# A change to a kernel

A Trainium2 kernel in Tile. Each change is traced through the code before it is run; then its result is given, and at the end why.

## The inputs

From the reference program:

~~~python
kernel_name = 'mk_adj_preln_d4_adj_64_d51e58'
~~~

The reference program's inputs, by name, type and shape:

~~~text
x: float32 [16, 1024, 64]
adj: float32 [16, 1024, 1024]
nodemask: bool [16, 1024]
L0_gnn_kernel: float32 [64, 64]
L1_gnn_W: float32 [64, 256]
L1_gnn_b: float32 [64]
L2_gnn_W1: float32 [64, 128]
L2_gnn_b1: float32 [128]
L2_gnn_W2: float32 [128, 64]
L2_gnn_b2: float32 [64]
L3_gnn_weight: float32 [64, 64]
L3_gnn_bias: float32 [64]
~~~

## The kernel

This version passes the check below. Parts that the changes do not touch are left out, as marked.

~~~python
import heapq
from contextlib import ExitStack
import numpy as np
import concourse.bass as bass
import concourse.tile as tile
from concourse import mybir
from concourse.bass import ds
from concourse.masks import make_identity
F32 = mybir.dt.float32
F16 = mybir.dt.float16
BF16 = mybir.dt.bfloat16
F8 = mybir.dt.float8e4
I32 = mybir.dt.int32
U32 = mybir.dt.uint32
# ... lines 15 to 19 left out
P = 128
N = 1024
T = N // P
HT = T // 2
F = 64
H = 128
K = 16
TG = 2
E = 8
C = 16
ROWS = (1024, 976, 848, 640, 452, 280, 160, 86, 42, 26, 16, 10, 8, 6, 4)
DILATED = 16
WIDTHS = ((0, 5, 8, 2), (5, 8, 4, 0))
# ... lines 33 to 39 stand in the diff
PASSES = 3
PERIOD = 474.0
LATER = dict(
    graph=-2909.0, rank=-1697.0, lists=-2440.0, table=-1118.0, layer1=688.0, sort=610.0, out=2073.0
)
# ... lines 45 to 49 left out
def rows_of(s):
    return [min(P, r - s * P) for r in ROWS if r > s * P]
def packed():
    parts = [(r, s, k) for s in range(T) for k, r in enumerate(rows_of(s)) if r < P]
    out = []
    for r, s, k in sorted(parts, reverse=True):
        for g in out:
            at = sum(x[3] for x in g)
            if at + r <= P:
                g.append((s, k, at, r))
                break
        else:
            out.append([(s, k, 0, r)])
    return out
# ... lines 64 to 69 left out
def over_features(v):
    return v.unsqueeze(2).to_broadcast([v.shape[0], v.shape[1], F])
# ... lines 72 to 78 left out
def over_tiles(v):
    return v.unsqueeze(1).to_broadcast([v.shape[0], T, v.shape[1]])
def _sizes(side, known):
    axes, inside = [], None
    for word in side.replace("(", " ( ").replace(")", " ) ").split():
        if word == "(":
            inside = []
        elif word == ")":
            axes.append(inside)
            inside = None
        elif inside is None:
            axes.append([word])
        else:
            inside.append(word)
    return axes
def rearranged(shape, pattern, known):
    left, right = (_sizes(x, known) for x in pattern.split("->"))
    known = dict(known)
# ... lines 97 to 101 left out
class Noted:
    def __init__(self, base, shape, make, dtype=None):
        self.base, self.shape, self.make = base, tuple(shape), make
        self.dtype = dtype or base.dtype
    def view(self, shape, f, dtype=None):
# ... lines 107 to 112 left out
        shape = np.broadcast_to(np.int8(0), self.shape)[key].shape
        return self.view(shape, lambda t: t[key])
    def rearrange(self, pattern, **known):
        shape = rearranged(self.shape, pattern, known)
        return self.view(shape, lambda t: t.rearrange(pattern, **known))
    def unsqueeze(self, axis):
        shape = self.shape[:axis] + (1,) + self.shape[axis:]
        return self.view(shape, lambda t: t.unsqueeze(axis))
    def to_broadcast(self, shape):
        return self.view(shape, lambda t: t.to_broadcast(shape))
# ... lines 123 to 125 left out
    def __init__(self, dtype, psum=False, room=None, loose=False):
        self.dtype, self.psum, self.room, self.loose = dtype, psum, room, loose
        self.tile, self.writers, self.readers, self.users = None, [], [], []
class PlanPool:
    def __init__(self, plan, pool, bufs, psum):
        self.plan, self.pool, self.bufs, self.psum = plan, pool, bufs, psum
        self.rooms = {}
    def tile(self, shape, dtype, name, tag=None, bufs=None):
        tag = tag or name
        bufs = bufs or self.bufs
        room = self.rooms.setdefault(tag, [])
        base = Base(dtype, self.psum, (room, len(room), bufs))
        room.append(base)
        def make():
            if base.tile is None:
                base.tile = self.pool.tile(list(shape), dtype, name=name, tag=tag, bufs=bufs)
            return base.tile
        return Noted(base, shape, make)
# ... lines 144 to 147 left out
class Plan:
# ... lines 149 to 154 left out
    def fixed(self, tile, dtype, loose=False):
        base = Base(dtype, loose=loose)
        return Noted(base, tile.shape, lambda: tile)
    def note(self, engine, op, args, kw):
        s = Step()
        s.at, s.engine, s.f, s.args, s.kw = len(self.steps), engine, op, args, kw
# ... lines 161 to 167 left out
        after = {}
# ... lines 169 to 173 left out
        for x in outs:
# ... lines 175 to 181 left out
            if b.room and not b.users:
                room, n, bufs = b.room
# ... lines 184 to 199 left out
        s.after = list(after.items())
        self.steps.append(s)
    def listed(self, links, want):
        left, ready = [0] * len(self.steps), [0.0] * len(self.steps)
        start, done = [0.0] * len(self.steps), []
        for after in links:
# ... lines 206 to 213 left out
        while len(done) < len(self.steps):
            best = None
            for e, at in enumerate(free):
                while wait[e] and wait[e][0][0] <= at:
# ... lines 218 to 233 left out
    def order(self):
        steps = self.steps
        on, back = ([[] for _ in steps] for _ in range(2))
        alone = [0.0] * len(steps)
# ... lines 238 to 248 left out
        want = [alone[s.at] + s.batch * PERIOD + LATER[s.stage] for s in steps]
        best = None
        for n in range(PASSES):
            start, done = self.listed(on, want)
            length = max(t + s.cost + s.land for t, s in zip(start, steps))
            if best is None or length < best[0]:
# ... lines 255 to 262 left out
    def issue(self):
        def real(x):
            return x.make() if isinstance(x, Noted) else x
        for s in self.order():
            f = getattr(getattr(self.nc, s.engine), s.f)
            f(*[real(x) for x in s.args], **{k: real(x) for k, x in s.kw.items()})
class PlanEngine:
    def __init__(self, plan, name):
        self.plan, self.name = plan, name
    def __getattr__(self, op):
        return lambda *args, **kw: self.plan.note(self.name, op, args, kw)
def cost(engine, op, out, ins, kw):
# ... lines 275 to 277 left out
    narrow = all(x.dtype in (BF16, F16) for x in wide)
# ... lines 279 to 283 left out
    if engine == "tensor":
# ... lines 285 to 287 left out
        if any(getattr(x, "dtype", None) in (BF16, F16) for x in (*wide, *kw.values())):
            return max(0.06, n * 0.28e-3), 0.25
        return max(0.1, n * 2.1e-3), 0.25
    if engine == "scalar":
        pointers = sum(isinstance(kw.get(x), Noted) for x in ("scale", "bias"))
        more = 0.15 if kw.get("accum_out") is not None else 0.0
        return 0.09 + 0.84e-3 * n + (0.0, 0.053, 0.187)[pointers] + more, 0.1
# ... lines 295 to 302 left out
    if op == "tensor_tensor" and narrow and not psum and n < N:
        return 0.067 + 0.7e-3 * n, 0.1
    if op == "tensor_tensor_scan":
        n = 2 * n
    return 0.067 + 1.045e-3 * n, 0.1
# ... lines 308 to 316 stand in the diff
        self.tc, self.nc, self.ins, self.out = tc, tc.nc, ins, out
        self.B = ins["x"].shape[0]
    def constants(self, pool, work, psum):
        nc, ins = self.nc, self.ins
        ident = pool.tile([P, P], F32, name="ident")
        make_identity(nc, ident)
        ident_bf = pool.tile([P, P], BF16, name="ident_bf")
        nc.vector.tensor_copy(ident_bf, ident)
        off_diag = pool.tile([P, P], BF16, name="off_diag")
        nc.vector.tensor_scalar(off_diag, ident, -1.0, 1.0, ALU.mult, ALU.add)
        self.ident, self.ident_bf, self.off_diag = ident, ident_bf, off_diag
# ... lines 328 to 339 left out
        wbd = pool.tile([P, 6, P], F32, name="wbd")
        nc.vector.memset(wbd, 0.0)
        for n, w in ((0, ins["L0_gnn_kernel"]), (5, ins["L3_gnn_weight"])):
            nc.sync.dma_start(out=wbd[0:F, n, 0:F], in_=w)
            nc.scalar.dma_start(out=wbd[F:P, n, F:P], in_=w)
# ... lines 345 to 349 left out
        for k in range(4):
            ps = psum.tile([P, F], F32, name="ps", tag="tr")
            nc.tensor.transpose(ps, wd[:, k].rearrange("o h f -> o (h f)"), ident[0:F, 0:F])
            nc.vector.tensor_copy(wbd[0:F, 1 + k, 0:F], ps[0:F])
            nc.vector.tensor_copy(wbd[F:P, 1 + k, F:P], ps[F:P])
        self.wbd = wbd
# ... lines 356 to 364 left out
        self.bias = {}
        for name in ("L1_gnn_b", "L2_gnn_b2", "L3_gnn_bias"):
            t = pool.tile([P, F], F32, name=f"bias_{name}")
            nc.sync.dma_start(
                out=t, in_=ins[name].rearrange("(o f) -> o f", o=1).to_broadcast([P, F])
# ... lines 370 to 376 stand in the diff
            for n in range(3):
                part = work.tile([1, F], BF16, name=f"bias_part{n}")
                nc.vector.tensor_copy(part, rest)
                nc.sync.dma_start(out=t[n : n + 1, :], in_=part)
                if n < 2:
# ... lines 382 to 385 left out
        rows = self.B * T
        m8 = work.tile([rows, P], ins["nodemask"].dtype, name="m8")
        nc.sync.dma_start(out=m8, in_=ins["nodemask"].rearrange("b (t p) -> (b t) p", p=P))
        mf = work.tile([rows, P], F32, name="mf")
        nc.vector.tensor_copy(mf, m8)
        ps = psum.tile([P, rows], F32, name="ps_m", tag="tr")
        nc.tensor.transpose(ps, mf, ident[0:rows, 0:rows])
        self.mask = pool.tile([P, rows], F32, name="mask")
# ... lines 394 to 397 left out
        self.over = pool.tile([P, rows], F32, name="over")
    def counted(self, pool, work, name, shape, pattern, base=0, step=0, dtype=F32):
# ... lines 400 to 405 left out
        out = pool.tile([P, *shape], dtype, name=name)
# ... lines 407 to 409 left out
    def sorted_constants(self, pool, work, psum):
# ... lines 411 to 415 left out
        self.ones8 = pool.tile([P, E], F32, name="ones8")
        nc.vector.memset(self.ones8, 1.0)
        self.ones8_bf = pool.tile([P, E], BF16, name="ones8_bf")
# ... lines 419 to 421 left out
        self.numbers = pool.tile([P, N + E], F16, name="numbers")
# ... lines 423 to 425 left out
        nc.vector.memset(self.numbers[:, N : N + E], 4.0 * N)
# ... lines 427 to 433 left out
        ps = psum.tile([w, P], F32, name="kvt", tag="tr")
# ... lines 435 to 437 left out
        self.before = pool.tile([w, w], BF16, name="before")
        nc.vector.tensor_scalar(self.before, kv[0:w, :], kvt, None, ALU.is_lt)
        d = self.counted(work, work, "col_past", [3 * P], [[1, 3 * P]], base=-P, step=-1)
        self.shift = pool.tile([P, 3 * P], F32, name="shift")
        nc.vector.tensor_scalar(self.shift, d, 0.0, None, ALU.is_equal)
        node = self.counted(work, work, "node_of", [HT, 2], [[P, HT], [HT * P, 2]], step=1)
# ... lines 444 to 449 left out
        place = self.counted(work, work, "place_of", [T], [[P, T]], step=1)
# ... lines 451 to 469 left out
        self.big = pool.tile([P, F], F32, name="big")
        nc.vector.memset(self.big, BIG)
        self.rows = [pool.tile([P, N + E], F32, name=f"row{n}") for n in range(ROW_BUFS)]
# ... lines 473 to 480 left out
    def pool(self, ctx, name, bufs, space=None):
        kw = {} if space is None else {"space": space}
# ... lines 483 to 490 left out
        def pool(what, bufs, space=None):
# ... lines 492 to 496 left out
        self.ps_tr = pool("ps_tr", 2, PSUM)
# ... lines 498 to 502 left out
    def feat(self, name, tag, bufs):
        if self.phase:
            tag, bufs = name, FAST_BUFS[self.phase][name]
# ... lines 506 to 508 left out
    def activations(self, name):
        return self.feat(name, "act", 3)
    def factor(self, name="factor"):
        return self.feat(name, "factor", 4)
# ... lines 513 to 526 left out
        nc.scalar.activation(sd, var, AF.Sqrt, bias=self.eps, scale=1.0 / F)
# ... lines 528 to 534 left out
    def product(self, at, u, plus_self):
        nc = self.nc
        ps = self.ps_prod.tile([P, HT * P], F32, name="prod")
        for j in range(T):
            for h in range(2):
                rows = ps[h * F : (h + 1) * F, :]
# ... lines 541 to 555 left out
    def times(self, ps, ft, n, start=True, stop=True, one_group=False):
        for q in range(HT):
            self.nc.tensor.matmul(
                ps[:, 2 * q : 2 * q + 2, :],
                lhsT=ft[:, q * P : (q + 1) * P],
                rhs=self.wbd[:, n, :],
                start=start and (q == 0 or not one_group),
                stop=stop and (q == HT - 1 or not one_group),
            )
    def node_major(self, ft):
        ps = self.ps_node.tile([P, T, F], F32, name="node")
# ... lines 567 to 571 left out
    def feature_major(self, x):
        ps = self.ps_node.tile([P, HT * P], F32, name="featm", tag="node")
        for q in range(HT):
            pair = x[:, 2 * q : 2 * q + 2, :].rearrange("p h f -> p (h f)")
# ... lines 576 to 579 left out
    def sorted_slots(self, cur, n, inner, other, p=1):
        nc = self.nc
        while p < n:
            k = p
            while k >= 1:
# ... lines 585 to 587 left out
                lo = 0 if k == p else k * inner
# ... lines 589 to 616 left out
        at = self.p_at.tile([P, T, N], F32, name="at")
# ... lines 618 to 634 left out
                    ps = self.ps_tr.tile([P, HT, P], F32, name="tr", tag="tr")
# ... lines 636 to 676 left out
    def neighbours(self, nbs, rems, over, key_all=None):
        nc = self.nc
        first = self.p_small.tile([P, T, K], F32, name="first")
# ... lines 680 to 700 left out
        idx = self.p_small.tile([P, T, K], U32, name="idx")
# ... lines 702 to 704 left out
        count = self.p_small.tile([P, T], F32, name="count")
        nc.vector.tensor_reduce(count, valid[:, :, 0 : K - 1], AX.X, ALU.add)
        weights = self.p_small.tile([P, T, K], F32, name="weights")
# ... lines 708 to 712 left out
    def quantiles(self, h, idx, weights, table):
        nc = self.nc
        agg = self.activations("agg")
        for g in range(T // TG):
# ... lines 717 to 719 left out
            av = a.rearrange("p (t k f) -> p t k f", t=TG, f=F)
# ... lines 721 to 748 left out
    def marked(self, pool, name, flags, n):
# ... lines 750 to 755 left out
        for at in range(0, width, 8):
# ... lines 757 to 766 left out
        many = pool.tile([1, 1], I32, name=f"{name}_many")
# ... lines 768 to 772 left out
        ps = psum.tile([1, n], F32, name=f"{name}_any", tag="tr")
        nc.tensor.matmul(ps, lhsT=self.ones, rhs=over, start=True, stop=True)
# ... lines 775 to 777 left out
    def sort_all(self, h, key_all, over, agg):
        nc, tc = self.nc, self.tc
        with tc.tile_pool(name="all", bufs=1) as pool:
            table = self.p_dram.tile([F, N], F32, name="table_f")
            ht = self.feature_major(h)
# ... lines 783 to 792 left out
            where, many = self.marked(pool, "slots", flags, T)
            many = nc.values_load(many[0:1, 0:1], min_val=0, max_val=T)
            with tc.For_i(0, many) as i:
                s = nc.values_load(where[0:1, ds(i, 1)], min_val=0, max_val=T - 1)
                near = pool.tile([P, N], F32, name="near")
# ... lines 798 to 801 left out
                count = pool.tile([P, 1], F32, name="count_n")
                nc.vector.tensor_reduce(count, near, AX.X, ALU.add)
                nc.vector.tensor_scalar(count, count, -1.0, None, ALU.add)
                weights = pool.tile([P, N], F32, name="weights_n")
# ... lines 806 to 809 left out
                for c in range(0, F, CG):
                    a = pool.tile([P, CG * N], F32, name="all_a")
                    b = pool.tile([P, CG * N], F32, name="all_b")
                    rows = [x.rearrange("p (c n) -> p c n", n=N) for x in (a, b)]
# ... lines 814 to 829 left out
    def redo(self):
        nc, tc = self.nc, self.tc
        with ExitStack() as ctx:
# ... lines 833 to 839 left out
            where, many = self.marked(pool, "batches", batch, self.B)
            many = nc.values_load(many[0:1, 0:1], min_val=0, max_val=self.B)
# ... lines 842 to 852 left out
        def pool(what, bufs, space=None):
# ... lines 854 to 858 left out
        self.p_lists = pool("lists", 2)
# ... lines 860 to 863 left out
        self.ps_tr = pool("ps_tr", 2, PSUM)
        self.ps = pool("ps", 1, PSUM)
# ... lines 866 to 869 left out
    def bank(self, kind, shape=(P, T, F)):
        return self.ps.tile(shape, F32, name=kind, tag="node" if self.phase == "_0" else kind)
    def fast_graph(self, b):
        nc = self.nc
        at = self.p_at.tile([P, T, N], F8, name="at")
# ... lines 875 to 884 left out
            ps = self.ps_tr.tile([P, T, P], BF16, name="tr")
# ... lines 886 to 895 left out
    def by_degree(self, b, n1, found):
# ... lines 897 to 901 left out
        nc.vector.tensor_tensor(
            hot,
            cls.unsqueeze(2).to_broadcast([P, T, C]),
            over_tiles(self.classes),
# ... lines 906 to 909 left out
        tb_ps = self.ps_tr.tile([P, HT * P], F32, name="tb", tag="tr")[0:w, 0:P]
        nc.tensor.matmul(tb_ps, lhsT=hot_flat, rhs=self.ones_bf, start=True, stop=True)
        tb = p.tile([w, P], BF16, name="tb_sb")
        nc.scalar.copy(tb, tb_ps)
        ps = self.ps_tr.tile([P, HT * P], F32, name="ranks", tag="tr")
        flat = ps[:, 0:w]
        ps = flat.rearrange("p (s c) -> p s c", s=T)
# ... lines 917 to 923 left out
        nc.vector.tensor_tensor(
            ge,
            rank.unsqueeze(2).to_broadcast([P, T, T + 1]),
            over_tiles(self.starts),
# ... lines 928 to 933 left out
        place = p.tile([P, T], F16, name="place")
        nc.vector.scalar_tensor_tensor(place, nth, -float(P), rank, ALU.mult, ALU.add)
        there = self.p_lists.tile([P, T, P], F16, name="there", bufs=1)
        nc.vector.tensor_tensor(
            there,
            over_tiles(self.numbers[:, 0:P]),
            place.unsqueeze(2).to_broadcast([P, T, P]),
# ... lines 941 to 943 left out
        nc.vector.tensor_scalar(pay[:, :, 0:E], found, float(N), None, ALU.min)
        nc.scalar.copy(pay[:, :, E], n1)
        nc.scalar.copy(pay[:, :, E + 1 : PAY], self.given[:, b * T : (b + 1) * T, :])
        moved = self.p_lists.tile([P, T, T, PAY], F16, name="moved", bufs=1)
        for s in range(T):
            nc.vector.tensor_tensor(
                moved[:, s],
                pay[:, s, :].unsqueeze(1).to_broadcast([P, T, PAY]),
                tile_hot[:, s, :].unsqueeze(2).to_broadcast([P, T, PAY]),
                ALU.mult,
            )
        ps = self.ps_tr.tile([P, HT * P], F32, name="sorted", tag="tr")
        ps = ps[:, 0 : T * PAY].rearrange("p (s c) -> p s c", s=T)
        for s in range(T):
            nc.tensor.matmul(
                ps.rearrange("p s c -> p (s c)"),
                lhsT=there[:, s, :],
                rhs=moved[:, s].rearrange("p s c -> p (s c)"),
# ... lines 962 to 968 stand in the diff
        nc.scalar.copy(meta, ps[:, :, E:PAY].rearrange("p s c -> p c s"))
        return near, meta
    def dilated(self, b, near, meta):
        nc = self.nc
        p = self.p_small
        node = meta[:, 1, :]
        over = self.overs[b]
        at_row = p.tile([P, 1], U32, name="at_row")
        nc.vector.tensor_scalar(at_row, node[:, 0:1], float(b * N), None, ALU.add)
# ... lines 978 to 987 left out
        past = self.p_lists.tile([P, N + E], BF16, name="past", bufs=1)
        nc.vector.scalar_tensor_tensor(
            past, self.numbers, near[:, 0, E - 1 : E], high, ALU.is_gt, ALU.mult
        )
        more = p.tile([P, E], U32, name="more")
        nc.vector.max_index(out=more, in_max=self.ones8_bf, in_values=past)
        nc.vector.tensor_scalar(near[:, 1, :], more, float(N), None, ALU.min)
        ones = p.tile([P, T + 1, E], F32, name="ones_found")
        nc.vector.tensor_scalar(ones, near, float(N), None, ALU.is_lt)
        many = p.tile([P, T + 1], F32, name="many")
        nc.vector.tensor_reduce(many, ones, AX.X, ALU.add)
        nc.vector.tensor_tensor(many[:, 1:2], many[:, 0:1], many[:, 1:2], ALU.add)
        nc.vector.tensor_tensor(over, many[:, 1 : T + 1], meta[:, 0, :], ALU.not_equal)
        own = p.tile([P, T + 1, E], F32, name="own")
        for lo, hi, first in ((0, 2, 0), (2, T + 1, 1)):
            n = hi - lo
            who = node[:, first : first + 1] if n == 2 else node[:, first:T].unsqueeze(2)
            who = who.unsqueeze(2) if n == 2 else who
            nc.vector.tensor_tensor(
                own[:, lo:hi, :], near[:, lo:hi, :], who.to_broadcast([P, n, E]), ALU.is_equal
            )
        nc.vector.scalar_tensor_tensor(near, own, float(N), near, ALU.mult, ALU.max)
        nc.vector.tensor_tensor(near, near, self.closed, ALU.max)
        good = p.tile([P, T + 1, E], F32, name="good")
        nc.vector.tensor_scalar(good, near, float(N), None, ALU.is_lt)
        near16 = near[:, 0:2, :].rearrange("p g e -> p (g e)")
        good16 = good[:, 0:2, :].rearrange("p g e -> p (g e)")
        cum = p.tile([P, 2 * E], F32, name="cum")
        nc.vector.tensor_tensor_scan(cum, good16, good16, 0.0, ALU.add, ALU.max)
        m = cum[:, 2 * E - 1 : 2 * E]
# ... lines 1018 to 1027 left out
        rem = p.tile([P, 2, 2 * E], F32, name="rem")
        which = p.tile([P, 2], F32, name="which")
        junk = p.tile([P, 2 * E], F32, name="junk16")
# ... lines 1031 to 1044 left out
        nc.vector.tensor_scalar(base, node[:, 0:1], FAR + float(b * N * N), None, ALU.add)
        where = p.tile([P, 2], U32, name="where")
        nc.vector.scalar_tensor_tensor(
            where, which, float(N), base.to_broadcast([P, 2]), ALU.mult, ALU.add
        )
        both = p.tile([2 * DILATED, 1], U32, name="both")
# ... lines 1051 to 1063 left out
        )
        nc.vector.tensor_tensor(rem[:, 0, :], rem[:, 0, :], rem[:, 1, :], ALU.add)
        nc.vector.tensor_tensor(good16, good16, rem[:, 0, :], ALU.subtract)
        nc.vector.scalar_tensor_tensor(
            near16, rem[:, 0, :], float(N), near16, ALU.mult, ALU.max
# ... lines 1069 to 1087 stand in the diff
        nc.vector.tensor_tensor(far, meta[:, 0, :], self.caps, ALU.is_gt)
        nc.vector.tensor_tensor(over, over, far, ALU.max)
        few = over[0 : 2 * DILATED, 0:1]
        nc.vector.tensor_tensor(few, few, hits, ALU.max)
        cnt = p.tile([P, T + 1], F32, name="cnt")
# ... lines 1093 to 1095 left out
        nc.vector.tensor_tensor(
            pos, self.taus, cnt[:, 1 : T + 1].unsqueeze(1).to_broadcast([P, 3, T]), ALU.mult
        )
        dist = p.tile([P, 3 * T, K], F32, name="dist")
        nc.vector.tensor_tensor(
            dist,
            self.ranks.unsqueeze(1).to_broadcast([P, 3 * T, K]),
            pos.rearrange("p n s -> p (n s)").unsqueeze(2).to_broadcast([P, 3 * T, K]),
            ALU.subtract,
        )
        nc.scalar.activation(dist, dist, AF.Abs)
        nc.scalar.activation(dist, dist, AF.Relu, bias=self.quarter, scale=-0.25)
        part = dist.rearrange("p (n s) k -> p n (s k)", n=3)
        weights = self.p_lists.tile([P, T, K], F32, name="weights")
# ... lines 1110 to 1116 stand in the diff
        self.nc.gpsimd.indirect_dma_start(
            out=out,
            out_offset=None,
            in_=table,
            in_offset=by_row(index),
            bounds_check=N,
            oob_is_err=False,
# ... lines 1124 to 1184 stand in the diff
                size = halves * n * F
                self.sorted_slots(r[:, 0:size], halves * n, F, o[:, 0:size], n)
            rv, ov = (x.rearrange("p (g k f) -> p g k f", g=count, f=F) for x in (r, o))
            if halves:
                w = weights[:, 0:1, 0 : halves * n].rearrange("p s (g k) -> p (s g) k", k=n)
                self.times_weights(ov[:, 0:halves], rv[:, 0:halves], w)
            self.times_weights(ov[:, halves:], rv[:, halves:], weights[:, lo + alone : hi, 0:n])
            k = n // 2
            while k > 1:
# ... lines 1194 to 1197 left out
            nc.vector.tensor_tensor(
                agg[:, lo + alone : hi, :], ov[:, halves:, 0, :], ov[:, halves:, 1, :], ALU.add
            )
            if halves:
                both = ov[:, 0:halves, 0, :]
                nc.vector.tensor_tensor(both, both, ov[:, 0:halves, 1, :], ALU.add)
                nc.vector.tensor_tensor(agg[:, 0, :], both[:, 0, :], both[:, 1, :], ALU.add)
        return agg
    def times_weights(self, out, x, w):
        self.nc.vector.tensor_tensor(
            out, x, w.unsqueeze(3).to_broadcast(list(out.shape)), ALU.mult
        )
    def parts(self, x):
        nc = self.nc
        rest = self.p_u.tile([P, T, F], F32, name="rest")
        lo = self.p_u.tile([P, T, F], BF16, name="lo")
        yield tops(x)
        nc.vector.tensor_tensor(rest, x, tops(x), ALU.subtract)
# ... lines 1216 to 1222 stand in the diff
            for j in range(T):
                for h in range(2):
                    nc.tensor.matmul(
                        ps[h * F : (h + 1) * F, :],
                        lhsT=part[:, slot(j), :],
                        rhs=at[:, j, h * HT * P : (h + 1) * HT * P],
                        start=n == 0 and j == 0,
                        stop=n == 2 and j == T - 1,
# ... lines 1231 to 1236 stand in the diff
    def add_turned(self, ps, x):
        for q in range(HT):
            self.nc.tensor.matmul(
                ps[:, q * P : (q + 1) * P],
                lhsT=x[:, 2 * q : 2 * q + 2, :].rearrange("p h f -> p (h f)"),
                rhs=self.ident,
# ... lines 1243 to 1245 left out
    def unsorted(self, agg, h, meta):
        nc = self.nc
        parts = list(self.parts(agg))
        ps = self.bank("prod", (P, HT * P))
        for s in range(T):
# ... lines 1251 to 1254 left out
            for n, part in enumerate(parts):
# ... lines 1256 to 1265 left out
        out = self.factor("ft_sb").rearrange("p s f -> p (s f)")
        nc.scalar.copy(out, ps)
        return out
    def graph_of(self, b, mask, over, key_all=None):
        at, rs, nbs, rems = self.graph(b, mask)
        return (at, rs, *self.neighbours(nbs, rems, over, key_all))
    def to_table(self, b, at, rs, product, table):
# ... lines 1273 to 1276 left out
        root = self.p_small.tile([P, T], F32, name="root")
        nc.vector.tensor_scalar(rs, rs, 1.0, None, ALU.add)
        nc.vector.tensor_scalar(root, rs, 1e-30, None, ALU.max)
        nc.scalar.activation(root, root, AF.Sqrt)
        d0 = self.p_small.tile([P, T], F32, name="d0")
        nc.vector.reciprocal(d0, root)
        nc.vector.tensor_scalar(rs, rs, 0.0, None, ALU.is_gt)
        nc.vector.tensor_tensor(d0, d0, rs, ALU.mult)
        d1 = self.p_small.tile([P, T], F32, name="d1")
        nc.vector.tensor_scalar(root, root, 1e-7, None, ALU.add)
        nc.vector.reciprocal(d1, root)
# ... lines 1288 to 1290 left out
        u = self.factor("u")
        self.relu_scaled(u, xc, sc)
        pt = product(at, u, True)
        ps = self.ps_node.tile([P, T, F], F32, name="node")
# ... lines 1295 to 1302 left out
        d11 = self.p_small.tile([P, T], F32, name="d11")
# ... lines 1304 to 1306 left out
        ht = self.feature_major(h)
        ps = self.ps_node.tile([P, T, F], F32, name="node")
# ... lines 1309 to 1311 left out
        nc.vector.tensor_tensor(x2, x2, over_tiles(self.bias["L1_gnn_b"]), ALU.add)
        acc = self.ps_acc.tile([P, T, F], F32, name="acc")
        for k in range(1, 4):
            pt = product(at, u, True)
# ... lines 1316 to 1332 left out
    def to_output(self, b, at, mask, product, x2, ot):
        nc = self.nc
        ps = self.ps_node.tile([P, T, F], F32, name="node")
# ... lines 1336 to 1349 left out
        nc.vector.tensor_tensor(y, ps, over_tiles(self.bias["L2_gnn_b2"]), ALU.add)
# ... lines 1351 to 1356 left out
        pt = product(at, u, False)
        ps = self.ps_node.tile([P, T, F], F32, name="node")
# ... lines 1359 to 1361 left out
        nc.vector.tensor_tensor(x4, x4, over_tiles(self.bias["L3_gnn_bias"]), ALU.add)
        for half in range(2):
            nc.scalar.dma_start(out=nodes(self.out[ds(b, 1)], half), in_=x4[:, half::2, :])
    def layers(self, b, mask, graph, redo):
        at, rs, idx, weights = graph
        table = self.p_dram.tile([N, F], F32, name="table")
# ... lines 1368 to 1372 left out
    def fast_normed(self, n, x, *factors):
        nc = self.nc
        p = self.p_small
        stats = p.tile([P, HT, 2, 3], F32, name=f"stats{n}")
        for q in range(HT):
            nc.vector.bn_stats(
                out=stats[:, q].rearrange("p h c -> p (h c)"),
                in_=x[:, 2 * q : 2 * q + 2, :].rearrange("p h f -> p f h"),
            )
        stats = stats.rearrange("p q h c -> p (q h) c")
        mean, var = stats[:, :, 1], stats[:, :, 2]
        sd = p.tile([P, T], F32, name=f"sd{n}")
        nc.scalar.activation(sd, var, AF.Sqrt, bias=self.eps, scale=1.0 / F)
        rstd = p.tile([P, T], F32, name=f"rstd{n}")
        nc.vector.reciprocal(rstd, sd)
        base = p.tile([P, T], F32, name=f"norm_bias{n}")
        nc.vector.scalar_tensor_tensor(base, mean, -1.0, rstd, ALU.mult, ALU.mult)
        out = []
        for m, f in enumerate(factors):
            if f is None:
                out.append((rstd, base))
                continue
            sc = p.tile([P, T], F32, name=f"sc{n}_{m}")
            nc.vector.tensor_tensor(sc, rstd, f, ALU.mult)
            bs = p.tile([P, T], F32, name=f"bs{n}_{m}")
            nc.vector.tensor_tensor(bs, base, f, ALU.mult)
            out.append((sc, bs))
        return out
    def by_node(self, out, x, func, scale, bias=None):
        for s in range(T):
            more = {} if bias is None else dict(bias=bias[:, s : s + 1])
            self.nc.scalar.activation(
                out[:, s, :], x[:, s, :], func, scale=scale[:, s : s + 1], **more
            )
    def biased(self, ps, name):
        self.nc.tensor.matmul(
            ps,
            lhsT=self.ones_bf[0:3, :],
            rhs=self.bias_parts[name].unsqueeze(1).to_broadcast([3, T, F]),
            start=True,
            stop=False,
        )
    def fast_to_table(self, b, at, rs, table):
        nc = self.nc
        x = self.p_x.tile([P, T, F], F32, name="x", bufs=5)
        for half in range(2):
            nc.sync.dma_start(out=x[:, half::2, :], in_=nodes(self.ins["x"][b : b + 1], half))
        root = self.p_small.tile([P, T], F32, name="root")
        nc.vector.tensor_scalar(rs, rs, 1.0, None, ALU.add)
        nc.vector.tensor_scalar(root, rs, 1e-30, None, ALU.max)
        nc.scalar.activation(root, root, AF.Sqrt)
        d0 = self.p_small.tile([P, T], F32, name="d0")
        nc.vector.reciprocal(d0, root)
        nc.vector.tensor_scalar(rs, rs, 0.0, None, ALU.is_gt)
        nc.vector.tensor_tensor(d0, d0, rs, ALU.mult)
        d1 = self.p_small.tile([P, T], F32, name="d1")
        nc.vector.tensor_scalar(root, root, 1e-7, None, ALU.add)
        nc.vector.reciprocal(d1, root)
        d11 = self.p_small.tile([P, T], F32, name="d11")
        nc.vector.tensor_tensor(d11, d1, d1, ALU.mult)
        norm, = self.fast_normed(0, x, d0)
        u = self.factor("u")
        self.by_node(u, x, AF.Relu, *norm)
        pt = self.fast_product(at, u, True)
        ps = self.bank("node")
        self.times(ps, pt, 0)
        y = self.p_x.tile([P, T, F], F32, name="y", bufs=1)
# ... lines 1440 to 1474 stand in the diff
        self.by_node(h, x, AF.Relu, *norm)
        for half in range(2):
            nc.scalar.dma_start(
                out=nodes(table[0:N, :].rearrange("(o n) f -> o n f", o=1), half),
                in_=h[:, half::2, :],
            )
        return x, h
    def fast_to_output(self, b, at, x, ot):
        nc = self.nc
        ps = self.bank("node")
        self.biased(ps, "L2_gnn_b2")
        for half in range(2):
            pm = self.bank("prod", (H, HT * P))
            nc.tensor.matmul(pm, lhsT=self.w1[:, half, :], rhs=ot, start=True, stop=True)
            hid = self.factor("hid").rearrange("p s f -> p (s f)")
            nc.scalar.activation(hid, pm, AF.Relu, bias=self.b1)
# ... lines 1491 to 1498 left out
        y = self.p_x.tile([P, T, F], F32, name="y", bufs=1)
        mask = self.mask[:, b * T : (b + 1) * T]
        self.by_node(y, ps, AF.Copy, mask)
        nc.vector.tensor_tensor(x, x, y, ALU.add)
        norm, = self.fast_normed(1, x, None)
        u = self.factor("u")
        self.by_node(u, x, AF.Relu, *norm)
        pt = self.fast_product(at, u, False)
        ps = self.bank("node")
        self.biased(ps, "L3_gnn_bias")
        self.times(ps, pt, 5, start=False, one_group=True)
# ... lines 1510 to 1512 left out
    def fast(self):
# ... lines 1514 to 1517 left out
        self.rows = [plan.fixed(t, F32) for t in self.rows]
# ... lines 1519 to 1522 left out
        def first(b):
            plan.batch, plan.stage, self.phase = b, "graph", "_g"
            at, n1, found = self.fast_graph(b)
            plan.stage = "rank"
            near, meta = self.by_degree(b, n1, found)
            plan.stage = "lists"
            lists = self.dilated(b, near, meta)
            self.phase, plan.stage = "_0", "table"
            table = self.tables[b % len(self.tables)]
            x, h = self.fast_to_table(b, at, n1, table)
            done[b] = at, table, lists, meta, x, h
        def second(b):
            plan.batch, plan.stage, self.phase = b, "sort", "_b"
            at, table, lists, meta, x, h = done.pop(b)
# ... lines 1537 to 1545 left out
        self.phase, self.nc = "", nc
        with self.tc.manual_schedule():
            plan.issue()
    def run(self):
        tc = self.tc
        with ExitStack() as ctx:
            const = ctx.enter_context(tc.tile_pool(name="const", bufs=1))
            self.p_tables = self.pool(ctx, "tables", 1, DRAM)
            with ExitStack() as inner:
                more = self.pool(inner, "more_const", 1)
                with tc.tile_pool(name="cwork", bufs=1) as work, tc.tile_pool(
# ... lines 1557 to 1567 left out
def kernel(**inputs):
# ... lines 1569 to 1585 left out
~~~

## The check

Each version is built for the chip and then run in the instruction-level simulator with its race detector on. The run must end, and the outputs must be finite and agree with the reference within bounds. A version can fail by a data race, a semaphore race, a deadlock, NaN or inf, wrong values, a read of memory that it has not written, or a refusal by the build. The simulator fills memory that was never written with NaN and refuses most reads of bytes that still belong to an earlier tile. Tile gives a tile its slot at its first write; tiles of one tag take their slots in the order in which the code first writes them, while other ready work may be reordered; a deadlock over slots is found when the kernel is built.

## Change 1, to the kernel above

~~~diff
--- before.py
+++ after.py
@@ -33,7 +33,7 @@
 PAY = E + 3
 FAST_BUFS = {
     "_0": dict(u=1, prod_sb=1),
-    "_1": dict(u=2, h=1, h2=2, prod_sb=2, ft_sb=1),
+    "_1": dict(u=2, h2=2, prod_sb=2, ft_sb=2),
     "_b": dict(agg=1, ft_sb=1, hid=1, u=1, prod_sb=1),
 }
 ROW_BUFS = 5
@@ -308,9 +308,8 @@
 class Phased:
     def __init__(self, kernel, pool):
         self.kernel, self.pool = kernel, pool
-    def tile(self, shape, dtype, name, tag=None, phase=None, **kw):
-        tag = (tag or name) + (self.kernel.phase if phase is None else phase)
-        return self.pool.tile(shape, dtype, name=name, tag=tag, **kw)
+    def tile(self, shape, dtype, name, tag=None, **kw):
+        return self.pool.tile(shape, dtype, name=name, tag=(tag or name) + self.kernel.phase, **kw)
 class Kernel:
     phase = ""
     def __init__(self, tc, ins, out):
@@ -370,7 +369,7 @@
             )
             self.bias[name] = t
         self.bias_parts = {}
-        for name in ("L1_gnn_b", "L2_gnn_b2", "L3_gnn_bias"):
+        for name in ("L2_gnn_b2", "L3_gnn_bias"):
             rest = work.tile([1, F], F32, name="bias_rest")
             nc.sync.dma_start(out=rest, in_=ins[name].rearrange("(o f) -> o f", o=1))
             t = pool.tile([3, F], BF16, name=f"parts_{name}")
@@ -962,7 +961,7 @@
                 start=s == 0,
                 stop=s == T - 1,
             )
-        near = self.p_lists.tile([P, T + 1, E], F32, name="near")
+        near = self.p_lists.tile([P, T + 1, E], F32, name="near", bufs=3)
         nc.scalar.copy(near[:, 0, :], ps[:, 0, 0:E])
         nc.scalar.copy(near[:, 2 : T + 1, :], ps[:, 1:T, 0:E])
         meta = self.p_lists.tile([P, 3, T], F32, name="meta", bufs=3)
@@ -1069,19 +1068,6 @@
         )
         idx = self.p_lists.tile([P, T + 1, E], U32, name="idx")
         nc.vector.tensor_copy(idx, near)
-        shared = packed()
-        ps = self.ps_tr.tile([P, HT * P], F32, name="shared", tag="tr")[:, 0 : len(shared)]
-        for g, group in enumerate(shared):
-            for n, (s, k, at, r) in enumerate(group):
-                nc.tensor.matmul(
-                    ps[:, g : g + 1],
-                    lhsT=self.shift[0:r, P - at : 2 * P - at],
-                    rhs=self.own(near, s)[0:r, k : k + 1],
-                    start=n == 0,
-                    stop=n == len(group) - 1,
-                )
-        shared_idx = self.p_lists.tile([P, len(shared)], U32, name="shared_idx")
-        nc.scalar.copy(shared_idx, ps)
         self_idx = self.p_lists.tile([P, T], U32, name="self_idx")
         nc.scalar.copy(self_idx, node)
         far = p.tile([P, T], F32, name="far")
@@ -1110,7 +1096,7 @@
         flat = weights.rearrange("p s k -> p (s k)")
         nc.vector.scalar_tensor_tensor(flat, part[:, 1], 2.0, part[:, 0], ALU.mult, ALU.add)
         nc.vector.tensor_tensor(flat, flat, part[:, 2], ALU.add)
-        return idx, shared_idx, self_idx, weights
+        return idx, near, self_idx, weights
     def own(self, idx, s):
         return idx[:, 0:2, :].rearrange("p g e -> p (g e)") if s == 0 else idx[:, s + 1, :]
     def gather(self, out, table, index):
@@ -1124,61 +1110,76 @@
         )
     def fast_quantiles(self, table, lists):
         nc = self.nc
-        idx, shared_idx, self_idx, weights = lists
+        idx, near, self_idx, weights = lists
         agg = self.activations("agg")
         shared = packed()
-        pieces, banks = {}, []
-        for g, group in enumerate(shared):
-            t = self.p_lists.tile([P, F], F32, name=f"staged{g}", bufs=1)
-            rows = sum(x[3] for x in group)
-            self.gather(t[0:rows, :], table, shared_idx[0:rows, g : g + 1])
-            for s, k, at, r in group:
-                n = len(pieces) % T
-                if n == 0:
-                    banks.append(self.ps_tr.tile([P, HT * P], F32, name="piece", tag="tr", phase="_g"))
-                piece = banks[-1][0:r, n * F : (n + 1) * F]
-                nc.tensor.matmul(
-                    piece,
-                    lhsT=self.shift[0:rows, P + at : P + at + r],
-                    rhs=t[0:rows, :],
-                    start=True,
-                    stop=True,
-                )
-                pieces[s, k] = piece
+        sorts, places = [], {}
         for lo, hi, n, halves in WIDTHS:
             alone = halves > 0
             count = hi - lo + halves - alone
             a = self.p_sort.tile([P, count * n * F], F32, name=f"a{n}", bufs=2)
+            sorts.append((lo, hi, n, halves, alone, count, a))
+            av = a.rearrange("p (g k f) -> p g k f", g=count, f=F)
+            for s in range(lo, hi):
+                for k in range(n * (halves if halves and s == 0 else 1)):
+                    group = k // n if s == 0 else s - lo + halves - alone
+                    places[s, k] = av, group, k % n
+        for s in range(T):
+            rows = rows_of(s)
+            empty = [k for k, r in enumerate(rows) if r < P]
+            empty += [k for q, k in places if q == s and k > len(rows)]
+            while empty:
+                av, group, k = places[s, empty[0]]
+                many = 1
+                while many < len(empty) and places[s, empty[many]][1:] == (group, k + many):
+                    many += 1
+                nc.scalar.copy(
+                    av[:, group, k : k + many, :],
+                    self.big.unsqueeze(1).to_broadcast([P, many, F]),
+                )
+                empty = empty[many:]
+        ps = self.bank("moved")
+        for g, group in enumerate(shared):
+            for n, (s, k, at, r) in enumerate(group):
+                nc.tensor.matmul(
+                    ps[:, 0, g : g + 1],
+                    lhsT=self.shift[0:r, P - at : 2 * P - at],
+                    rhs=self.own(near, s)[0:r, k : k + 1],
+                    start=n == 0,
+                    stop=n == len(group) - 1,
+                )
+        shared_idx = self.p_lists.tile([P, len(shared)], U32, name="shared_idx")
+        nc.scalar.copy(shared_idx, ps[:, 0, 0 : len(shared)])
+        pieces = [(g, *x) for g, group in enumerate(shared) for x in group]
+        staged = {}
+        for first in range(0, len(pieces), T):
+            ps = self.bank("moved")
+            some = pieces[first : first + T]
+            for n, (g, s, k, at, r) in enumerate(some):
+                rows = sum(x[3] for x in shared[g])
+                if g not in staged:
+                    staged[g] = self.p_lists.tile([P, F], F32, name=f"staged{g}", bufs=1)
+                    self.gather(staged[g][0:rows, :], table, shared_idx[0:rows, g : g + 1])
+                nc.tensor.matmul(
+                    ps[0:r, n, :],
+                    lhsT=self.shift[0:rows, P + at : P + at + r],
+                    rhs=staged[g][0:rows, :],
+                    start=True,
+                    stop=True,
+                )
+            for n, (g, s, k, at, r) in enumerate(some):
+                av, group, i = places[s, k]
+                nc.scalar.copy(av[0:r, group, i, :], ps[0:r, n, :])
+        for lo, hi, n, halves, alone, count, a in sorts:
             b = self.p_sort.tile([P, count * n * F], F32, name=f"b{n}", bufs=1)
-            av = a.rearrange("p (g k f) -> p g k f", g=count, f=F)
-            def place(s, k):
-                return (k // n, k % n) if s == 0 else (s - lo + halves - alone, k)
             for s in range(lo, hi):
                 rows = rows_of(s)
-                cap = len(rows)
-                empty = [k for k, r in enumerate(rows) if r < P]
-                empty += range(cap + 1, n * (2 if halves and s == 0 else 1))
-                while empty:
-                    group, k = place(s, empty[0])
-                    many = 1
-                    while many < len(empty) and place(s, empty[many]) == (group, k + many):
-                        many += 1
-                    nc.scalar.copy(
-                        av[:, group, k : k + many, :],
-                        self.big.unsqueeze(1).to_broadcast([P, many, F]),
-                    )
-                    empty = empty[many:]
-                own = self.own(idx, s)
-                group, k = place(s, cap)
-                self.gather(av[:, group, k, :], table, self_idx[:, s : s + 1])
+                av, group, i = places[s, len(rows)]
+                self.gather(av[:, group, i, :], table, self_idx[:, s : s + 1])
                 for k, r in enumerate(rows):
                     if r == P:
-                        group, i = place(s, k)
-                        self.gather(av[:, group, i, :], table, own[:, k : k + 1])
-            for (s, k), piece in pieces.items():
-                if lo <= s < hi:
-                    group, i = place(s, k)
-                    nc.scalar.copy(av[0 : piece.shape[0], group, i, :], piece)
+                        av, group, i = places[s, k]
+                        self.gather(av[:, group, i, :], table, self.own(idx, s)[:, k : k + 1])
             r = self.sorted_slots(a, n, F, b)
             o = b if r is a else a
             if halves:
@@ -1216,7 +1217,7 @@
         yield tops(rest)
         nc.vector.tensor_tensor(lo, rest, tops(rest), ALU.subtract)
         yield lo
-    def fast_product(self, at, u, plus_self):
+    def fast_product(self, at, u, plus_self, more=None):
         nc = self.nc
         ps = self.bank("prod", (P, HT * P))
         for n, part in enumerate(self.parts(u)):
@@ -1231,6 +1232,8 @@
                     )
             if plus_self and n == 0:
                 self.add_turned(ps, u)
+            if more and n == 0:
+                nc.tensor.matmul(ps, lhsT=more[0], rhs=more[1], start=False, stop=False)
         out = self.factor("prod_sb").rearrange("p s f -> p (s f)")
         nc.scalar.copy(out, ps)
         return out
@@ -1440,35 +1443,29 @@
         self.by_node(y, ps, AF.Relu, d0)
         nc.vector.tensor_tensor(x, x, y, ALU.add)
         self.phase, self.plan.stage = "_1", "layer1"
-        norm, = self.fast_normed(0, x, None)
-        h = self.activations("h")
-        self.by_node(h, x, AF.Relu, *norm)
+        norm, = self.fast_normed(0, x, root)
         u = self.factor("u")
-        nc.vector.tensor_tensor(u, h, over_features(d1), ALU.mult)
+        self.by_node(u, x, AF.Relu, *norm)
         ps = self.bank("node", (P, HT * P))
         for q in range(HT):
-            pair = h[:, 2 * q : 2 * q + 2, :].rearrange("p h f -> p (h f)")
+            pair = u[:, 2 * q : 2 * q + 2, :].rearrange("p h f -> p (h f)")
             nc.tensor.transpose(ps[:, q * P : (q + 1) * P], pair, self.ident)
-        ht = self.factor("ft_sb").rearrange("p s f -> p (s f)")
-        nc.scalar.copy(ht, ps)
+        gt = self.factor("ft_sb").rearrange("p s f -> p (s f)")
+        nc.scalar.copy(gt, ps)
         ps = self.bank("node")
-        self.biased(ps, "L1_gnn_b")
-        self.times(ps, ht, 1, start=False, one_group=True)
-        nc.vector.tensor_tensor(x, x, ps, ALU.add)
-        acc = self.bank("acc")
-        for k in range(1, 4):
-            pt = self.fast_product(at, u, True)
-            self.times(acc, pt, 1 + k, start=k == 1, stop=k == 3, one_group=True)
-            if k < 3:
-                ps = self.bank("node")
-                for q in range(HT):
-                    nc.tensor.transpose(
-                        ps[:, 2 * q : 2 * q + 2, :], pt[:, q * P : (q + 1) * P], self.ident
-                    )
-                u = self.factor("u")
-                self.by_node(u, ps, AF.Copy, d11)
+        self.times(ps, gt, 4)
+        for k in range(3, 0, -1):
+            u = self.factor("u")
+            self.by_node(u, ps, AF.Copy, d11)
+            pt = self.fast_product(at, u, True, (self.wbd[:, k, :], gt))
+            ps = self.bank("node")
+            for q in range(HT):
+                nc.tensor.transpose(
+                    ps[:, 2 * q : 2 * q + 2, :], pt[:, q * P : (q + 1) * P], self.ident
+                )
         y = self.p_x.tile([P, T, F], F32, name="y", bufs=1)
-        self.by_node(y, acc, AF.Copy, d1)
+        self.by_node(y, ps, AF.Copy, d1)
+        nc.vector.tensor_tensor(x, x, over_tiles(self.bias["L1_gnn_b"]), ALU.add)
         nc.vector.tensor_tensor(x, x, y, ALU.add)
         norm, = self.fast_normed(1, x, None)
         h = self.activations("h2")
~~~

### Trace

1. The hunks in order.
 - `FAST_BUFS["_1"]`: `h` goes, `ft_sb` goes from 1 to 2.
 - `Phased.tile`: the `phase` argument goes; a tag always takes the current phase.
 - `bias_parts`: `L1_gnn_b` is dropped.
 - `near`: `bufs=3`.
 - `dilated`: the `shared` matmuls and `shared_idx` leave; `near` is returned in their place.
 - `fast_quantiles`: fills, index matmuls, staged gathers and pieces come first, through PSUM bank tag `moved`; then come the full gathers and sorts.
 - `fast_product`: optional extra matmul `more`.
 - Layer 1: powers of the graph summed in `acc` become a nested form in `node`; `acc` goes.

2. Buffers of `_1`. `feat` uses the name as tag. `h` was `[P, T, F]` F32, 8·64·4 = 2048 bytes; the added `ft_sb` slot is 2048 bytes if F32. The only new small tiles are `sc0_0` and `bs0_0` under `_1`, 32 bytes each, and one `near` slot of 9·8·4 = 288 bytes. Growth is small. Is a removed `h` still asked for? `h = self.activations("h")` is deleted and `h2` keeps its entry.

3. PSUM banks. The `tr` tag in `_g` has 2 bufs; `[P, HT * P]` F32 is 512 words, one bank. In `_0` every kind maps to `node`: 1. `_1` had `prod`, `node`, `acc`: 3. `_b` had `prod`, `node`: 2. Total 8. Afterwards `acc` is gone and `moved` in `_b` is added: 2+1+2+3 = 8. `moved` has the default shape `(P, T, F)`, 2048 bytes, one bank. If `fast_quantiles` runs under `_b`, as `second` sets before its left-out lines, the sum fits the 8 banks the Trainium skill gives. The old `phase="_g"` request, the only printed caller, is removed with its parameter.

4. Dropped bias parts. Who reads `bias_parts["L1_gnn_b"]`? Only `self.biased(ps, "L1_gnn_b")`, which is deleted. The replacement reads `self.bias["L1_gnn_b"]`, written by DMA in `constants` under exactly that name, shape `[P, F]`. `over_tiles` gives `[P, T, F]`, equal to `x`. Both operands are in SBUF on VectorE: legal.

5. Lifetime of `near`. It is now read by the matmuls in `second(b)`. Could `near` of batch b+3 be first written before those reads are noted? `meta` is allocated beside it with `bufs=3`, and the same `done` tuple carries it into `second(b)`. `near` is read in the sort, and `idx`, with the same consumer, is a list tile whose allocation carries no `bufs`. The slot distance matches `meta`, so this closes. Is `near` changed after `idx` was made? The printed lines between `tensor_copy(idx, near)` and the return do not write it; lines 1093 to 1095 are left out and are not judged.

6. Filling `a`. `WIDTHS` gives (0,5,8,2) and (5,8,4,0). Slot 0: k = 0..15, group k//8. Slots 1..4: group s+1, k 0..7. Slots 5..7: groups 0..2, k 0..3. `count` is 5+2-1 = 6, groups 0..5: in range. `rows_of(0)` has 15 entries, of which k = 7..14 are below 128. The first run takes k=7: group 0, index 7. The next entry is (1, 0), not (0, 8), so the run stops at one. The second run is group 1, indices 0..6. k=15 is the self gather in group 1, index 7.
 Slot 3 has 5 rows (640, 256, 464... after subtraction capped at P, last 68): k=4 is filled, k=5 is self, k=6,7 are filled. Slot 7 has 2 rows: k=1 (80 rows) filled, self at 2, k=3 filled. Every column has a writer before `sorted_slots`, so no unwritten read arises.

7. Correction to step 6: slot 3's rows are 128, 128, 128, 128 and 452-384 = 68. The count of 5 and the conclusion stand.

8. Packing. The partial pieces have 86, 80, 80, 68, 42, 32, 26, 24, 16, 10, 8, 6, 4 rows: 13 pieces. First fit gives bins 128, 128, 128 and 98: 4 groups. `ps[:, 0, g : g + 1]` uses columns 0..3 of the first `moved` tile. Each group's first matmul has `start=True`. The Trainium skill says on PSUM that this clears the bank's written bits and not its data. Does group 1's start spoil group 0? Group 0 has ended, and no accumulation on column 0 follows. Outputs span 128 partitions because `shift` is sliced P wide, so `shared_idx` reads written words.

9. Chunks of pieces. first=0 takes 8, first=8 takes 5. `moved` has one buf: index tile, then chunk 0, then chunk 1. Is each predecessor's reader noted before the next first write? `nc.scalar.copy(shared_idx, ps[...])` precedes chunk 0's matmuls, and chunk 0's eight copies precede chunk 1's. No cycle: chunk 0 needs `staged`, which needs `shared_idx`, which needs only the finished index bank. A group split over both chunks is gathered once by `if g not in staged`. Staged rows `0:rows` equal the matmul's contraction rows, all written. Each piece goes to `places[s, k]` with its own r rows, after the big fill of that column; both are ScalarE writes to the same tile in code order. ScalarE may read PSUM.

10. `a8` and `a4` now live together before either sort. Their tags differ and each has 2 bufs, as before; `b` is still allocated inside its sort loop. No new slot is asked for.

11. `more` in `fast_product`. `self.wbd[:, k, :]` is `[128,128]`, `gt` `[128,512]`, output `[128,512]` F32: one bank and legal. Is the order right with respect to starts? Both halves h=0 and h=1 start at n=0, j=0, and all 16 matmuls at n=0 precede the new one. So bits are set on all four quadrants and all 512 columns, and `start=False` accumulates. The stops come at n=2. `add_turned` already places F32 products at the same point.

12. Layouts. `gt` column block q, partition half h holds slot 2q+h. The product puts rows `h*F` with columns `h * HT * P` onward, the same slot arrangement as `add_turned`, which reads `x[:, 2*q : 2*q+2]`. `wbd` has W on both diagonal blocks for indices 1..4, so the result is the transpose of g·W in matching positions.

13. Algebra. Old: h·W1 + d1·(P1·W2 + P2·W3 + P3·W4), P1 = Â·d1·h, P(k+1) = Â·d1²·Pk. New: g = root·h with root = 1/d1. Start g·W4; k=3: d11·g·W4 = d1·h·W4, then Â of it plus g·W3; k=2 adds g·W2; k=1 adds g·W1; finally times d1. d1·g·W1 = h·W1, and W4 passes through Â three times. Equal. Is root the matching value? It is read after `+ 1e-7`, from which `d1` is the reciprocal, and it is positive, so Relu commutes with it. `fast_normed` scales both `rstd` and `base` by it.

14. Slots in the loop. `gt` takes one `ft_sb` and is held for three products. `u` has two slots: g's readers are its transposes, noted before the later `u` writes. `node` has one bank: its readers `by_node(u, ...)` precede the product, and the next `node` write follows that product's copy. The last `node` is read by `y`, then free. `root` gains a reader inside the same `first(b)`, before batch b+1 notes its `root`, like `d1`.

15. Weighing. Banks stay at 8, indices and every sort column are covered, and the recurrence matches exactly. The riskiest new access is the late read of `near` in the sort phase, closed by `bufs=3` beside `meta`. Residual risk lies in left-out plan lines and the exact SBUF total. The forecast is a pass.

Verdict before the run: it passes the check (chance of passing: 86 in 100).

### Result

The version passed the check.

## Why change 1 passed

A near version deadlocked:

~~~text
DeadlockException: Deadlock detected!
Tile moved_2140 (needed by I-2141, InstMatmult from kernel.py::268) is waiting for a slot of tag 'moved_b' of pool 'fast_ps' (bufs=1); all of that tag's slots are held by moved_1994.
If the tiles on a line above must be live at the same time, raise bufs= for their tag or give some of them another tag.
  line 1575, in kernel: with tile.TileContext(nc) as tc:
~~~

From that version to this one:

~~~diff
--- before.py
+++ after.py
@@ -1114,4 +1114,29 @@
         agg = self.activations("agg")
         shared = packed()
+        sorts, places = [], {}
+        for lo, hi, n, halves in WIDTHS:
+            alone = halves > 0
+            count = hi - lo + halves - alone
+            a = self.p_sort.tile([P, count * n * F], F32, name=f"a{n}", bufs=2)
+            sorts.append((lo, hi, n, halves, alone, count, a))
+            av = a.rearrange("p (g k f) -> p g k f", g=count, f=F)
+            for s in range(lo, hi):
+                for k in range(n * (halves if halves and s == 0 else 1)):
+                    group = k // n if s == 0 else s - lo + halves - alone
+                    places[s, k] = av, group, k % n
+        for s in range(T):
+            rows = rows_of(s)
+            empty = [k for k, r in enumerate(rows) if r < P]
+            empty += [k for q, k in places if q == s and k > len(rows)]
+            while empty:
+                av, group, k = places[s, empty[0]]
+                many = 1
+                while many < len(empty) and places[s, empty[many]][1:] == (group, k + many):
+                    many += 1
+                nc.scalar.copy(
+                    av[:, group, k : k + many, :],
+                    self.big.unsqueeze(1).to_broadcast([P, many, F]),
+                )
+                empty = empty[many:]
         ps = self.bank("moved")
         for g, group in enumerate(shared):
@@ -1126,55 +1151,34 @@
         shared_idx = self.p_lists.tile([P, len(shared)], U32, name="shared_idx")
         nc.scalar.copy(shared_idx, ps[:, 0, 0 : len(shared)])
-        pieces = {}
-        for g, group in enumerate(shared):
-            t = self.p_lists.tile([P, F], F32, name=f"staged{g}", bufs=1)
-            rows = sum(x[3] for x in group)
-            self.gather(t[0:rows, :], table, shared_idx[0:rows, g : g + 1])
-            for s, k, at, r in group:
-                n = len(pieces) % T
-                if n == 0:
-                    ps = self.bank("moved")
-                pieces[s, k] = ps[0:r, n, :]
+        pieces = [(g, *x) for g, group in enumerate(shared) for x in group]
+        staged = {}
+        for first in range(0, len(pieces), T):
+            ps = self.bank("moved")
+            some = pieces[first : first + T]
+            for n, (g, s, k, at, r) in enumerate(some):
+                rows = sum(x[3] for x in shared[g])
+                if g not in staged:
+                    staged[g] = self.p_lists.tile([P, F], F32, name=f"staged{g}", bufs=1)
+                    self.gather(staged[g][0:rows, :], table, shared_idx[0:rows, g : g + 1])
                 nc.tensor.matmul(
-                    pieces[s, k],
+                    ps[0:r, n, :],
                     lhsT=self.shift[0:rows, P + at : P + at + r],
-                    rhs=t[0:rows, :],
+                    rhs=staged[g][0:rows, :],
                     start=True,
                     stop=True,
                 )
-        for lo, hi, n, halves in WIDTHS:
-            alone = halves > 0
-            count = hi - lo + halves - alone
-            a = self.p_sort.tile([P, count * n * F], F32, name=f"a{n}", bufs=2)
+            for n, (g, s, k, at, r) in enumerate(some):
+                av, group, i = places[s, k]
+                nc.scalar.copy(av[0:r, group, i, :], ps[0:r, n, :])
+        for lo, hi, n, halves, alone, count, a in sorts:
             b = self.p_sort.tile([P, count * n * F], F32, name=f"b{n}", bufs=1)
-            av = a.rearrange("p (g k f) -> p g k f", g=count, f=F)
-            def place(s, k):
-                return (k // n, k % n) if s == 0 else (s - lo + halves - alone, k)
             for s in range(lo, hi):
                 rows = rows_of(s)
-                cap = len(rows)
-                empty = [k for k, r in enumerate(rows) if r < P]
-                empty += range(cap + 1, n * (2 if halves and s == 0 else 1))
-                while empty:
-                    group, k = place(s, empty[0])
-                    many = 1
-                    while many < len(empty) and place(s, empty[many]) == (group, k + many):
-                        many += 1
-                    nc.scalar.copy(
-                        av[:, group, k : k + many, :],
-                        self.big.unsqueeze(1).to_broadcast([P, many, F]),
-                    )
-                    empty = empty[many:]
-                own = self.own(idx, s)
-                group, k = place(s, cap)
-                self.gather(av[:, group, k, :], table, self_idx[:, s : s + 1])
+                av, group, i = places[s, len(rows)]
+                self.gather(av[:, group, i, :], table, self_idx[:, s : s + 1])
                 for k, r in enumerate(rows):
                     if r == P:
-                        group, i = place(s, k)
-                        self.gather(av[:, group, i, :], table, own[:, k : k + 1])
-            for (s, k), piece in pieces.items():
-                if lo <= s < hi:
-                    group, i = place(s, k)
-                    nc.scalar.copy(av[0 : piece.shape[0], group, i, :], piece)
+                        av, group, i = places[s, k]
+                        self.gather(av[:, group, i, :], table, self.own(idx, s)[:, k : k + 1])
             r = self.sorted_slots(a, n, F, b)
             o = b if r is a else a
~~~

The place most likely to break is the tag `moved` in phase `_b`, which has one slot (`self.ps = pool("ps", 1, PSUM)`; the near version's message says `bufs=1`). Three tiles pass through it: the index tile, a chunk of 8 pieces, and a chunk of 5.

In the near version both chunks' matmuls stood ahead of the sort loop, and the only reads of the pieces, `nc.scalar.copy(av[0 : piece.shape[0], group, i, :], piece)`, stood inside it. The second chunk's first matmul therefore came before the reads that would free the first chunk. The message has `moved_2140`, needed by I-2141, waiting for the slot held by `moved_1994`. These are likely the second and first chunks, since the index tile's one reader, the copy to `shared_idx`, already stood before both.

This version ends each chunk with `nc.scalar.copy(av[0:r, group, i, :], ps[0:r, n, :])` before the next `self.bank("moved")`. Those copies need `av` and the BIG fills earlier, so the first hunk moves both up.

The rule comes from the message and the stated first-write order: with one slot, no reader of a tile may wait for the next tile's first write or, where `manual_schedule` fixes each engine's order as here, stand behind work that does. No skill page is needed. What `note` does with `b.room` is partly left out.

The trace in hindsight. The forecast was right. Step 9 decided it: it puts "chunk 0's eight copies" before chunk 1's matmuls. The one false item is step 6's list of slot 3's rows ("640, 256, 464..."), which step 7 itself corrects to four of 128 and one of 68; the count of 5 and the fills stand. Recounted: 13 pieces, groups of 2, 3, 5 and 3 pieces filling 128, 128, 128 and 98 rows, chunks of 8 and 5, banks 2+1+2+3 = 8.

Step 3 assumed that `fast_quantiles` runs under `_b`; the tag `moved_b` in the near version's message confirms it. The pass settles, for the build and simulator, the open SBUF total and the plan lines named in step 15, and the unseen lines 1093 to 1095 of step 5. A chip run is not run.

To carry over. When PSUM pieces are staged through a tag with one slot and there is more than one chunk, check that every copy out of a chunk stands before the next chunk's first matmul, and that the destination's allocation and fills were moved ahead of those copies.
